# A change to a kernel

A Trainium2 kernel in raw Bass. Each change is traced through the code before it is run; then its result is given, and at the end why.

## The inputs

From the reference program:

~~~python
kernel_name = 'mk_xattn_ffn_d2_seqx_r4_0936c1'
~~~

The reference program's inputs, by name, type and shape:

~~~text
x: float32 [4, 512, 512]
ctx_2048: float32 [4, 1601, 512]
mask_BxS2_ik0: int32 [4, 1601]
L0_xattn_wq: float32 [512, 512]
L0_xattn_bq: float32 [512]
L0_xattn_wkv: float32 [1024, 512]
L0_xattn_bkv: float32 [1024]
L0_xattn_wp: float32 [512, 512]
L0_xattn_bp: float32 [512]
L0_ffn_W1: float32 [2048, 512]
L0_ffn_W2: float32 [512, 2048]
L1_xattn_Wq: float32 [512, 512]
L1_xattn_bq: float32 [512]
L1_xattn_Wk: float32 [512, 512]
L1_xattn_bk: float32 [512]
L1_xattn_Wv: float32 [512, 512]
L1_xattn_bv: float32 [512]
L1_xattn_Wo: float32 [512, 512]
L1_xattn_bo: float32 [512]
L1_xattn_ln_gamma: float32 [512]
L1_xattn_ln_beta: float32 [512]
L1_xattn_residual_scale: float32 []
L1_ffn_W_up: float32 [512, 512]
L1_ffn_W_down: float32 [512, 512]
L1_ffn_W_gate: float32 [8, 512]
L1_ffn_W_expert: float32 [512, 512]
~~~

## The kernel

This version passes the check below. Parts that the changes do not touch are left out, as marked.

~~~python
import math
from contextlib import ExitStack
from itertools import chain
import concourse.bass as bass
from concourse import mybir
F32 = mybir.dt.float32
F32R = mybir.dt.float32r
BF16 = mybir.dt.bfloat16
I32 = mybir.dt.int32
ALU = mybir.AluOpType
ACT = mybir.ActivationFunctionType
AX = mybir.AxisListType
P = 128
B, S, D, T, H, FF, NE = 4, 512, 512, 1601, 16, 2048, 8
DH = D // H
KT = D // P
RT = S // P
HPG = P // DH
NG = H // HPG
UNITS = B * NG
TT = -(-T // P)
TP = T + T % 2
TROWS = [min(P, T - P * i) for i in range(TT)]
# ... lines 24 to 30 left out
class Banks:
    def __init__(self, slots):
        self.slots, self.at, self.where = slots, -1, {}
        self.free, self.taken, self.turn = {s: None for s in slots}, {s: 0 for s in slots}, 0
    def take(self, key, among=None):
        self.turn += 1
        self.at = min(among or self.slots, key=lambda s: self.taken[s])
        self.taken[self.at] = self.turn
        self.where[key] = self.at
        return self.at, self.free[self.at]
    def freed_by(self, sem, value):
        self.free[self.at] = (sem, value)
class Chain:
    def __init__(self, sem):
        self.sem, self.n = sem, 0
# ... lines 46 to 61 left out
        self.rows, self.cols = sbuf("f0_rows0", [P, RT, D]), sbuf("f0_cols", [P, RT, D])
# ... lines 63 to 68 left out
        self.den, self.rec, self.two = (sbuf(f"sums_{name}", [P, SUMS]) for name in ("den", "rec", "two"))
# ... lines 70 to 77 left out
        self.rows, self.ahead, self.small, self.rec, self.delta = rows, ahead, small, rec, delta
# ... lines 79 to 87 left out
        self.on_pe, self.copy_acc, self.copy_den = on_pe, copy_acc, copy_den
# ... lines 89 to 101 left out
def build(nc, a, out):
    with ExitStack() as stack:
        V, A, M, G, Y = nc.vector, nc.scalar, nc.tensor, nc.gpsimd, nc.sync
# ... lines 105 to 135 left out
            def sem(name):
                mine.append(held.enter_context(nc.semaphore(f"{stage}_{name}")))
                return mine[-1]
# ... lines 139 to 166 left out
        def norm_on_dve(own, nm, rows, normed, turn, done, counted=None):
# ... lines 168 to 175 left out
            V.tensor_scalar(nm.ve[:], nm.mv[:, :, 1], EPS, None, ALU.add).then_inc(nm.var_ready, 1)
# ... lines 177 to 196 left out
        def invert_on_pool(own, cols, done):
# ... lines 198 to 201 left out
            G.tensor_tensor(cols.rec[:], cols.den[:], cols.rec[:], ALU.mult).then_inc(done, 1)
        def sums_of(dram, b):
            return dram[b * NG:(b + 1) * NG].rearrange("u j s -> (u j s)").rearrange("(p c) -> p c", c=SUMS)
        def load_inverses(dst, b, sem):
            for j in range(HPG):
                load(dst[j * DH:(j + 1) * DH, :, :], rec_d[b * NG:(b + 1) * NG, j, :].partition_broadcast(DH), sem)
        def turn_on_dve(own, win_max, pair, cols, columns, all_done):
# ... lines 209 to 213 left out
            V.tensor_reduce(cols[:, :, 97:104:2], pair[:], AX.X, ALU.add, negate=True).then_inc(columns, 1)
        def spread_on_dve(turned_columns, queries, done):
            for j in range(0, HPG, 2):
                V.tensor_copy(queries[96:128, j:j + 2, :],
                              turned_columns[96:128, :].unsqueeze(1).to_broadcast([DH, 2, S])).then_inc(done, 1)
# ... lines 219 to 242 left out
        G.affine_select(out=ident[:], in_=ident[:], compare_op=ALU.not_equal, fill=1.0,
                        base=0, pattern=[[-1, P]], channel_multiplier=1)
        V.memset(minus_half[:], -0.5)
        nc.all_engine_barrier()
        class SplitWeights:
# ... lines 248 to 251 left out
            def add(self, sbuf, name, dram, width, padded=None):
                n = dram.shape[0] // P
                hi = sbuf(f"{name}_hi", [P, n, padded or width], F32R)
                lo = sbuf(f"{name}_lo", [P, n, padded or width], F32R)
                for k in range(n):
                    for c in range(0, width, 512):
                        w = min(512, width - c)
                        self.tiles.append((dram[k * P:(k + 1) * P, c:c + w], hi[:, k, c:c + w], lo[:, k, c:c + w], w))
                return hi, lo
            def on_sp(self, j):
                src, _, _, w = self.tiles[j]
                i, before = j % len(self.stage), j - len(self.stage)
                if before >= 0 and before % self.turns:
                    Y.wait_ge(self.lo_pool, before // 2 + 1)
                elif before >= 0:
                    Y.wait_ge(self.lo_dve, before // self.turns + 1)
# ... lines 268 to 293 left out
        def kv_and_q_projection(context, rows, next_k, next_q, win_max):
            with ExitStack() as scope:
# ... lines 296 to 645 left out
                def dve_program():
# ... lines 647 to 729 left out
                    V.tensor_reduce(pick[96:128, :], ident[96:128, 96:104].rearrange("p (j two) -> p j two", two=2),
                                    AX.X, ALU.add).then_inc(picked, 1)
# ... lines 732 to 734 left out
                    for b in range(B):
# ... lines 736 to 746 left out
                        for n in range(2):
                            for g in range(NG):
# ... lines 749 to 751 left out
                                for c, (c0, cw) in enumerate(KCH):
                                    i = tile_index(b, n, g * len(KCH) + c)
                                    V.wait_ge(k_hi_done, k_index(b, n, g, c) + 1)
                                    V.scalar_tensor_tensor(
                                        out=kt_lo[s][:, c0:c0 + cw], in0=bank(kv_banks.where[i])[:, 0:cw],
                                        scalar=bk[n][:, g:g + 1], in1=f32(kt_hi[s][:, c0:c0 + cw]),
                                        op0=ALU.add, op1=ALU.subtract).then_inc(evicted, 1)
# ... lines 759 to 764 left out
                            for t, height in enumerate(TROWS):
# ... lines 766 to 770 left out
                                V.tensor_tensor(v_out[v % NV][0:height, :], bank(kv_banks.where[i])[0:height, :],
                                                bv[n][0:height, :], ALU.add).then_inc(evicted, 1)
# ... lines 773 to 790 left out
                def sp_program():
# ... lines 792 to 880 left out
                    for b in range(B):
# ... lines 882 to 884 left out
                        for n in range(2):
# ... lines 886 to 903 left out
                            for t, height in enumerate(TROWS):
# ... lines 905 to 920 left out
                pe_program()
                act_program()
                dve_program()
                pool_program()
                sp_program()
# ... lines 926 to 933 stand in the diff
                k_st = [*next_k, sbuf("k_st02", [P, HPG, TP], F32R)]
# ... lines 935 to 941 stand in the diff
                o_sb = sbuf("o_sb0", [P, RT, P])
                max_pair = sbuf("max_pair", [P, RT, HPG, 2])
                max_cols = sbuf("max_cols", [P, RT, P])
                own = Chain(sem("dve_own"))
                set_up, rows_set = sem("set_up"), sem("rows_set")
                kq_landed = [sem(f"kq_landed{s}") for s in range(NSLOT)]
# ... lines 948 to 953 stand in the diff
                turned_ps, turned = sem("turned_ps"), sem("turned")
                nm = Norm(sbuf, sem, "first")
                tables, o_landed, x_landed, row_max = sem("tables"), sem("o_landed"), sem("x_landed"), sem("row_max")
                o_coded, q_ps, q_turned = sem("o_coded"), sem("q_ps"), sem("q_turned")
                y_ps, y_done, normed = sem("y_ps"), sem("y_done"), sem("normed")
                score_banks, windows = Banks((0, 1, 7)), Banks((1, 2))
                window = lambda slot: psum[:, 2 * slot:2 * slot + 2, :]
                acc, den = bank(6), bank(7)
                def tile(u, t):
                    return u * TT + t
                def score(u, t, j):
                    return tile(u, t) * HPG + j
# ... lines 966 to 987 stand in the diff
                        vu, vt = divmod(i - LAG, TT)
                        yield (u, t) if u < UNITS else None, (vu, vt) if vu >= 0 else None
                def pe_program():
                    def max_of(u, i):
                        s, (j, r, c) = u % NSLOT, window_of(i)
                        slot, free = windows.take(("max", u, i))
# ... lines 994 to 1002 left out
                        windows.freed_by(max_done, max_window(u, i) + 1)
                    def turn(u):
                        slot, free = windows.take(("turn", u))
# ... lines 1006 to 1011 left out
                        windows.freed_by(turned, 2 * u)
                    def closing(u):
                        slot, free = windows.take(("close", u))
                        M.wait_ge(*free)
                        M.wait_ge(den_copied, u + 1)
# ... lines 1017 to 1021 left out
                        windows.freed_by(o_done, u + 1)
                    def scores(u, t, j):
                        s, rows = u % NSLOT, TROWS[t]
                        slot, free = score_banks.take(("score", u, t, j), among=(0, 1, 7) if three_banks(u, t) else (0, 1))
                        if free:
                            M.wait_ge(*free)
                        if u == 1 and t == j == 0:
                            M.wait_ge(rows_set, 32)
                        if u and t == 0 and j % 2 == 0:
                            M.wait_ge(turned, 2 * (u - 1) + j // 2 + 1)
# ... lines 1032 to 1037 stand in the diff
                            M.wait_ge(v_landed[u % 2], 32 * (u // 2 + 1))
                            if u:
                                M.wait_ge(acc_copied, u)
                        M.wait_ge(exp_done, score(u, t, HPG))
                        for j in range(HPG):
                            m = M.matmul(acc[j * DH:(j + 1) * DH, :], v_st[u % 2][0:rows, t, j * DH:(j + 1) * DH],
                                         pr[0:rows, j, :], start=(t == 0), stop=(t == TT - 1))
                        if t < pooled_tiles(u):
                            m.then_inc(tile_read, 1)
                            return
# ... lines 1048 to 1066 stand in the diff
                            windows.take(("quantised", half))
                            windows.freed_by(o_coded, 1)
                    def first_codes():
                        for half in range(2):
                            slot, free = windows.take(("codes", half))
# ... lines 1072 to 1075 left out
                            windows.freed_by(q_turned, half + 1)
                    def first_projection():
                        for half in range(2):
                            slot, free = windows.take(("first", half))
# ... lines 1080 to 1088 left out
                            windows.freed_by(y_done, 2 * half + 2)
                    for now, behind in steps():
                        coming = [(now[0] + 1, i) for i in windows_at(now[1])] if now and now[0] + 1 < UNITS else []
                        paired = now and three_banks(*now)
                        if now and not paired:
                            scores(*now, 0)
                        if coming:
                            max_of(*coming[0])
                        if paired:
                            scores(*now, 0)
                        if now:
                            scores(*now, 1)
                        if coming[1:]:
# ... lines 1102 to 1109 stand in the diff
                            if now[1] == TURN_AT and now[0] + 1 < UNITS:
                                turn(now[0] + 1)
                            if not paired:
                                scores(*now, 2)
                        if coming[2:]:
                            max_of(*coming[2])
                        if now:
                            if paired:
                                scores(*now, 2)
                            scores(*now, 3)
                            if now == (UNITS - 2, TURN_AT):
                                quantising()
                            if now == (UNITS - 1, CODES_AT):
                                first_codes()
                            if now == (UNITS - 1, ROWS_AT):
                                first_projection()
                    last_sum(UNITS - 1)
                    closing(UNITS - 1)
                def act_program():
                    def exps(u, t):
                        rows, i = TROWS[t], tile(u, t)
                        if i >= NPROBS:
# ... lines 1132 to 1138 stand in the diff
                                         bank(score_banks.where["score", u, t, j])[0:rows, :], ACT.Exp,
                                         scale=1.0 / ROOT).then_inc(exp_done, 1)
                    def copy_acc(u):
                        A.wait_ge(accumulated, u + 1)
                        if u:
                            A.wait_ge(closed_ps, u)
                        A.activation(acc_sb[:], acc, ACT.Copy).then_inc(acc_copied, 1)
                    def copy_den(u):
                        A.wait_ge(summed, u + 1)
                        A.activation(den_sb[:], den, ACT.Copy).then_inc(den_copied, 1)
                    for now, behind in steps():
                        if now:
# ... lines 1151 to 1158 stand in the diff
                        j, r, c = window_of(i)
                        V.wait_ge(max_ps, max_window(u, i) + 1)
                        V.tensor_reduce(win_max[:, r, j, c:c + 1], window(windows.where["max", u, i])[:, :, 0:MV],
                                        AX.XY, ALU.max).then_inc(max_done, 1)
                    def turn(u):
                        turn_on_dve(own, win_max, max_pair, max_cols, columns, (max_done, max_window(u + 1, 0)))
                    def spread(u):
                        V.wait_ge(turned_ps, u)
                        spread_on_dve(window(windows.where["turn", u])[:, 0, :], q_st[u % NSLOT], turned)
                    def closing(u):
# ... lines 1169 to 1172 left out
                        s = own.after(V.reciprocal(rec[:], ps[:, 1, 0:S:DH].rearrange("p (r j) -> p r j", j=HPG)))
# ... lines 1174 to 1176 left out
                        V.tensor_tensor(o_sb[:].rearrange("p r (j d) -> p (r j) d", d=DH),
                                        ps[:, 0, :].rearrange("p (n d) -> p n d", d=DH),
                                        rec[:].rearrange("p r j -> p (r j)").unsqueeze(2).to_broadcast([P, RT * HPG, DH]),
# ... lines 1180 to 1187 left out
                    def quantise():
# ... lines 1189 to 1198 left out
                        for half in range(2):
                            V.wait_ge(own.sem, s)
                            s = own.after(V.tensor_scalar(quantised(half), quantised(half), -127.0, MAGIC,
                                                          ALU.max, ALU.add))
# ... lines 1203 to 1212 left out
                    def first_rows():
                        V.wait_ge(tables, 16 * 3)
                        V.wait_ge(x_landed, 16)
                        for r in range(RT):
# ... lines 1217 to 1222 left out
                            s = own.after(V.tensor_tensor(y, y, first.bp[:], ALU.add))
                            V.wait_ge(own.sem, s)
                            V.tensor_tensor(first.rows[:, r, :], y, first.rows[:, r, :], ALU.add).then_inc(y_done, 1)
                    s = own.after(V.memset(max_cols[:], 0.0))
                    V.memset(ones[:], 1.0).then_inc(set_up, 1)
                    V.wait_ge(own.sem, s)
                    for now, behind in steps():
                        coming = [(now[0] + 1, i) for i in windows_at(now[1])] if now and now[0] + 1 < UNITS else []
                        for one in coming[:2]:
                            max_of(*one)
                        if now and now[0] and now[1] == close_at(now[0]):
                            closing(now[0] - 1)
                        for one in coming[2:]:
                            max_of(*one)
                        if now and now[1] == TURN_AT - 1 and now[0] + 1 < UNITS:
                            turn(now[0] + 1)
                        if now == (UNITS - 2, TURN_AT - 1):
                            first_maxima()
                        if now and now[1] == TURN_AT and now[0] + 1 < UNITS:
                            spread(now[0] + 1)
                        if now == (UNITS - 2, TURN_AT):
                            quantise()
                        if now == (UNITS - 1, CODES_AT):
                            first_codes()
                        if now == (UNITS - 1, ROWS_AT):
                            first_rows()
                            V.wait_ge(y_done, RT)
                            for _ in norm_on_dve(own, nm, first.rows, first.cols, 0, normed):
# ... lines 1251 to 1268 stand in the diff
                        s = u % NSLOT
                        for quarter in range(NQ):
                            rows = slice(quarter * DH, (quarter + 1) * DH)
                            load(k_st[s][rows, :, :], (k_hi, k_lo, k_hi)[quarter][0][u].rearrange("(j d) t -> d j t", d=DH),
                                 kq_landed[s])
                            load(q_st[s][rows, :, :], (q_hi, q_hi, q_lo)[quarter][0][u].rearrange("(j d) t -> d j t", d=DH),
                                 kq_landed[s])
                    def load_v(u):
                        v_src = v_rows[0][u // NG][:, (u % NG) * P:(u % NG + 1) * P]
                        load(v_st[u % 2][:, 0:TT - 1, :], v_src[0:(TT - 1) * P, :].rearrange("(t p) c -> p t c", p=P),
                             v_landed[u % 2])
                        load(v_st[u % 2][0:TROWS[-1], TT - 1, :], v_src[(TT - 1) * P:T, :], v_landed[u % 2])
# ... lines 1281 to 1285 left out
                    for s, v in enumerate(v_stored):
                        Y.wait_ge(v, 16 * len(range(s, B * 2 * TT, len(v_stored))))
                    for s in (1, 2):
                        load(k_st[s][96:128, :, :], k_st[0][96:128, :, :], rows_set)
                    for u in range(UNITS):
                        if u == 1:
                            clear_retired()
                        if u + 2 < UNITS:
                            if u + 2 >= NSLOT:
                                Y.wait_ge(scored, score(u, 0, 0))
                            load_kq(u + 2)
                        if u == UNITS - 2:
                            Y.wait_ge(scored, score(u, 0, 0))
                            load(first.cols[:], rows_of(o_rows_0, 0), o_landed)
                            load(first.rows[:], rows_of(x_in, 0), x_landed)
                            load(first.wt[:], wp_t_d, tables)
                            load(first.w_row[:], wp_row_d, tables)
                            load(first.bp[:], a["bp0"].partition_broadcast(P), tables)
                        if u:
                            if u + 1 < UNITS:
                                Y.wait_ge(accumulated, u)
                                load_v(u + 1)
                            store_o(u - 1)
                    store_o(UNITS - 1)
                pe_program()
                act_program()
                dve_program()
                pool_program()
                sp_program()
                close()
                return o_stored
        def ffn_0_and_q_projection_1(first, all_stored, early_k, x_hi, x_lo, v_view, mask_i, bound):
            with ExitStack() as scope:
# ... lines 1319 to 1349 left out
                f_read, summed, added, stored = sem("f_read"), sem("summed"), sem("added"), sem("stored")
# ... lines 1351 to 1359 left out
                def w1(h, f):
                    flat = early_k[h][:].rearrange("p j t -> p (j t)")
# ... lines 1362 to 1366 left out
                def pe_program():
                    def take(key):
                        slot, free = hidden.take(key)
                        if free:
                            M.wait_ge(*free)
                        return bank(slot)
# ... lines 1373 to 1439 left out
                    def second_half(b, f):
# ... lines 1441 to 1443 left out
                        if f == 0 and b:
                            M.wait_ge(added, b * RT)
                        for r in range(RT):
# ... lines 1447 to 1449 left out
                            if f == FT - 1:
                                m.then_inc(summed, 1)
# ... lines 1452 to 1572 left out
                def dve_program():
                    def projected(b):
                        now = rows[b % 2]
# ... lines 1576 to 1581 left out
                        for r in range(RT):
# ... lines 1583 to 1594 left out
                            V.tensor_tensor(now[:, r, :], now[:, r, :], y[r % 2][:], ALU.add).then_inc(y_done, 1)
# ... lines 1596 to 1604 left out
                    def queries(b):
                        V.wait_ge(added, (b + 1) * RT)
# ... lines 1607 to 1653 left out
                    def block_added(b, r):
                        V.wait_ge(summed, b * RT + r + 1)
                        V.tensor_tensor(rows[b % 2][:, r, :], bank(4 + r), rows[b % 2][:, r, :], ALU.add).then_inc(added, 1)
# ... lines 1657 to 1692 left out
                    V.wait_ge(added, B * RT)
# ... lines 1694 to 1711 left out
                def sp_program():
# ... lines 1713 to 1747 left out
                    for i in range(B * FT):
# ... lines 1749 to 1764 left out
                        if f == 4 and b:
                            Y.wait_ge(added, b * RT)
# ... lines 1767 to 1785 left out
                    Y.wait_ge(added, B * RT)
# ... lines 1787 to 1807 left out
        def attention_1(k_st, q_st, early_v, bound, cols, acc_sb, den_sb, carried, last, probs_at_end, beta, rows_given):
            n, NQ, NSLOT = 1, 4, 3
            POOLED = [0, 1, 3, 4, 6, 7, 9, 10]
            FIRST_SUM, W, NPROBS = 2, 2, 6
            HALVES = HPG // W
            HIGH_PARTS = {(UNITS - 1, TT * HALVES - 4): (0,), (UNITS - 1, TT * HALVES - 3): (1, 2), (UNITS - 1, TT * HALVES - 2): (3,)}
            PER_TURN, ACC_COPY, DEN_COPY, LAST_SUM = 3, (1, 0), (2, 2), 2
            VALUES = [[-2], [-1], [0, 1], [2], [3, 4], [5], [6, 7], [8], [9, 10]]
            TURNS, SUM_LATER = len(VALUES), TT - 3
            with ExitStack() as scope:
# ... lines 1818 to 1820 left out
                probs = [sbuf(f"probs{n}{i}", [P, HPG, S]) for i in range(NPROBS - 2)] + probs_at_end
                pooled = [last.delta, sbuf(f"pooled{n}1", [P, HPG, S])]
                ones = sbuf(f"ones{n}", [P, DH])
                acc, den = bank(6), bank(7)
                own = Chain(sem("pool_own"))
                set_up = sem("set_up")
                kq_landed = [sem(f"kq_landed{s}") for s in range(NSLOT)]
                v_landed = [sem(f"v_landed{s}") for s in range(2)]
                scored, clipped, exp_done = sem("scored"), sem("clipped"), sem("exp_done")
                tile_read, pool_added, summed = sem("tile_read"), sem("pool_added"), sem("summed")
                accumulated, acc_copied, den_copied = sem("accumulated"), sem("acc_copied"), sem("den_copied")
# ... lines 1832 to 1836 left out
                def tile(u, t):
                    return u * TT + t
                def score(u, t, half):
                    return tile(u, t) * HALVES + half
# ... lines 1841 to 1844 left out
                def pooled_tiles(u):
                    return POOLED if u < UNITS - 1 else POOLED[:-4]
                def adds(u):
                    return sum(len(pooled_tiles(v)) - 1 for v in range(u))
                def pool_reads(u, t):
                    return adds(u) + max(pooled_tiles(u).index(t), 1)
# ... lines 1851 to 1858 left out
                def values(u, t):
                    rows, pr = TROWS[t], probs[tile(u, t) % NPROBS]
                    if t == 0:
                        if u:
                            M.wait_ge(v_landed[u % 2], v_count(u))
                            M.wait_ge(acc_copied, u)
                    M.wait_ge(exp_done, score(u, t, HALVES))
# ... lines 1866 to 1868 left out
                    if t in pooled_tiles(u):
                        m.then_inc(tile_read, 1)
                    elif t == TT - 1:
                        m.then_inc(accumulated, 1)
                def sums(u, t):
                    if t not in pooled_tiles(u):
                        rows, pr = TROWS[t], probs[tile(u, t) % NPROBS]
                        if t == FIRST_SUM and u:
                            M.wait_ge(den_copied, u)
                        elif t == FIRST_SUM:
                            M.wait_ge(set_up, 1)
# ... lines 1880 to 1882 left out
                        m.then_inc(tile_read, 1)
                def last_sum(u):
                    M.wait_ge(pool_added, adds(u + 1))
                    for j in range(HPG):
                        m = M.matmul(den[j * DH:(j + 1) * DH, :], ones[:], pooled[u % 2][:, j, :],
                                     start=False, stop=True)
                    m.then_inc(summed, 1)
# ... lines 1890 to 1895 left out
                def pe_program():
                    def take(key):
                        slot, free = windows.take(key)
                        if free:
                            M.wait_ge(*free)
                        return psum[:, 2 * slot:2 * slot + 2, :]
# ... lines 1902 to 1924 left out
                def copy_acc(u):
                    A.wait_ge(accumulated, u + 1)
                    if u:
                        A.wait_ge(acc_stored, 16 * u)
                    A.activation(acc_sb[:], acc, ACT.Copy).then_inc(acc_copied, 1)
                def copy_den(u):
                    A.wait_ge(summed, u + 1)
                    if u:
                        A.wait_ge(den_stored, 16 * u)
                    A.activation(den_sb[:], den, ACT.Copy).then_inc(den_copied, 1)
                def act_program():
                    def exps(u, t, half):
                        rows, i = TROWS[t], tile(u, t)
                        dst = probs[i % NPROBS][0:rows, half * W:half * W + W, :]
                        A.wait_ge(clipped, score(u, t, half) + 1)
                        A.activation(dst, dst, ACT.Exp, scale=1.0 / ROOT).then_inc(exp_done, 1)
# ... lines 1941 to 1950 left out
                def dve_program():
                    def clip(u, t, half):
# ... lines 1953 to 1956 left out
                        if half == 0 and i >= NPROBS:
                            V.wait_ge(tile_read, i - NPROBS + 1)
                            pu, pt = divmod(i - NPROBS, TT)
                            if pt in pooled_tiles(pu):
                                V.wait_ge(pool_added, pool_reads(pu, pt))
                        V.wait_ge(scored, score(u, t, half) + 1)
# ... lines 1963 to 1967 left out
                    V.memset(ones[:], 1.0).then_inc(set_up, 1)
                    V.memset(cols.two[:], 2.0 - 1e-8).then_inc(set_up, 1)
                    for u, k, halves, _ in turns():
                        for half in halves:
                            clip(*half)
                        if k == 0 and inverting(u) is not None:
                            V.wait_ge(den_landed, 16 * (inverting(u) + 1))
                            V.reciprocal(cols.rec[:], cols.den[:]).then_inc(divided, 1)
# ... lines 1976 to 1979 left out
                def pool_program():
                    for u in range(UNITS):
                        for k in range(1, len(pooled_tiles(u))):
                            t = pooled_tiles(u)[k]
                            this = probs[tile(u, t) % NPROBS]
                            G.wait_ge(exp_done, score(u, t, HALVES))
                            if k == 1:
                                if u >= 2:
                                    G.wait_ge(summed, u - 1)
                                before = probs[tile(u, POOLED[0]) % NPROBS]
                            else:
                                G.wait_ge(pool_added, adds(u) + k - 1)
                                before = pooled[u % 2]
                            G.tensor_tensor(pooled[u % 2][:], before[:], this[:], ALU.add).then_inc(pool_added, 1)
                            if k == 2 and inverting(u) is not None:
                                if u == NG + 1:
                                    G.wait_ge(set_up, 2)
# ... lines 1997 to 2005 left out
                    for r in range(RT):
                        G.tensor_tensor(last.rows[:, r, :], last.rows[:, r, :], beta[:], ALU.add).then_inc(last.beta_added, 1)
# ... lines 2008 to 2010 left out
                def store_acc():
                    Y.wait_ge(acc_copied, UNITS)
                    store(o_t_1[UNITS - 1], acc_sb[:], last.stored)
                def store_den():
                    Y.wait_ge(acc_stored, 16 * (UNITS - 1))
                    Y.wait_ge(den_stored, 16 * (UNITS - 1))
                    Y.wait_ge(den_copied, UNITS)
                    store(den_d[UNITS - 1], den_sb[0:P:DH, :], last.stored)
                def sp_program():
# ... lines 2020 to 2033 left out
                    for u in range(UNITS):
# ... lines 2035 to 2037 left out
                        if u == 2:
                            Y.wait_ge(scored, score(1, 0, 0))
                            clear_retired()
                        if u + 1 < UNITS:
                            if u + 1 >= NSLOT:
                                Y.wait_ge(scored, score(u + 2 - NSLOT, 0, 0))
# ... lines 2044 to 2049 left out
                        if u == UNITS - 1:
                            Y.wait_ge(scored, score(u - 1, 0, 0))
                            Y.wait_ge(rec_stored, 16 * (B - 1))
                            next(last.ahead)
                        if u:
                            Y.wait_ge(accumulated, u)
# ... lines 2056 to 2059 left out
                            Y.wait_ge(acc_copied, u)
                            store(o_t_1[u - 1], acc_sb[:], acc_stored)
                            Y.wait_ge(den_copied, u)
# ... lines 2063 to 2068 left out
                    Y.wait_ge(scored, score(UNITS - 1, 0, 0))
# ... lines 2070 to 2082 left out
        def out_projection_and_ffn_1(sem, close, spare, w, cols, bo, gamma, beta, w_landed, rows_given, last, ending,
                                     load_half):
            with ExitStack() as scope:
# ... lines 2086 to 2112 left out
                down_ps, added = sem("down_ps"), sem("added")
# ... lines 2114 to 2116 left out
                def pe_program():
                    def take(key, among=None):
                        slot, free = banks.take(key, among)
                        if free:
                            M.wait_ge(*free)
                        return bank(slot)
# ... lines 2123 to 2252 left out
                def dve_program():
# ... lines 2254 to 2263 left out
                    def projected(b):
# ... lines 2265 to 2267 left out
                        for r in range(RT):
                            V.wait_ge(d_ps, b * RT + r + 1)
                            V.tensor_tensor(delta[:, r, :], bank(banks.where["d", b, r]), bo[:],
                                            ALU.add).then_inc(d_read, 1)
# ... lines 2272 to 2276 left out
                            if r == RT - 1:
                                V.tensor_scalar(nm.ve[:], nm.mv[:, :, 1], rs2[:, 0:1], EPS, ALU.mult,
                                                ALU.add).then_inc(nm.var_ready, 1)
# ... lines 2280 to 2299 left out
                        for r in range(RT + 1):
                            if r < RT:
                                V.scalar_tensor_tensor(out=x[:, r, :], in0=delta[:, r, :], scalar=nm.r[:, r:r + 1],
                                                       in1=x[:, r, :], op0=ALU.mult, op1=ALU.add).then_inc(x_done, 1)
# ... lines 2304 to 2328 left out
                    for b in range(B):
                        side = projected(b + 1) if b + 1 < B else iter(())
                        advance(side, 2)
                        for f in range(KT):
# ... lines 2333 to 2351 left out
                            if f == 2:
# ... lines 2353 to 2362 left out
                                if b == 0:
                                    V.wait_ge(den_landed, 16)
                                    V.reciprocal(cols.rec[:], cols.den[:]).then_inc(divided, 1)
# ... lines 2366 to 2368 left out
                        for r in range(RT):
                            V.wait_ge(ex_ps, b * RT + r + 1)
                            V.scalar_tensor_tensor(out=x[:, r, :], in0=bank(banks.where["ex", b, r]),
                                                   scalar=weight[:, r:r + 1], in1=x[:, r, :], op0=ALU.mult,
                                                   op1=ALU.add).then_inc(ex_read, 1)
                            advance(side, 3)
                        for r in range(RT):
# ... lines 2376 to 2378 left out
                            V.tensor_tensor(x[:, r, :], bank(banks.where["down", b, r]), x[:, r, :],
                                            ALU.add).then_inc(added, 1)
# ... lines 2381 to 2385 left out
                def pool_program():
# ... lines 2387 to 2395 left out
                    def given(b):
                        x = rows[b % 2]
                        G.wait_ge(x_landed[b % 2], 16 * (b // 2 + 1))
                        for r in range(RT):
                            G.tensor_tensor(x[:, r, :], x[:, r, :], beta[:], ALU.add).then_inc(beta_added, 1)
# ... lines 2401 to 2413 left out
                def sp_program():
# ... lines 2415 to 2438 left out
                    for b in range(B):
# ... lines 2440 to 2447 left out
                        Y.wait_ge(added, (b + 1) * RT)
# ... lines 2449 to 2561 left out
~~~

## The check

Each version is built for the chip and then run in the instruction-level simulator with its race detector on. The run must end, and the outputs must be finite and agree with the reference within bounds. A version can fail by a data race, a semaphore race, a deadlock, NaN or inf, wrong values, a read of memory that it has not written, or a refusal by the build. The simulator fills memory that was never written with NaN and refuses most reads of bytes that still belong to an earlier tile.

## Change 1, to the kernel above

~~~diff
--- before.py
+++ after.py
@@ -926,8 +926,8 @@
                 close()
                 return v_stored
         def attention_0(next_k, next_q, win_max, first, v_stored):
-            NQ, NSLOT, NPROBS, LAG, TURN_AT, WINDOWS = 3, 3, 8, 2, 11, 3
-            LAST_SUM, CODES_AT, ROWS_AT = 1, 3, 5
+            NQ, NSLOT, NPROBS, LAG, TURN_AT, WINDOWS = 3, 3, 9, 2, 11, 3
+            SUM_AT, CODES_AT, ROWS_AT = 5, 3, 7
             with ExitStack() as scope:
                 sbuf = allocator(scope)
                 sem, close = opened("b")
@@ -935,7 +935,7 @@
                 q_st = [*next_q, sbuf("q_st02", [P, HPG, S], F32R)]
                 v_st = [sbuf(f"v_st0{s}", [P, TT, P]) for s in range(2)]
                 probs = [sbuf(f"probs0{i}", [P, HPG, S]) for i in range(NPROBS)]
-                pooled = [sbuf(f"pooled0{i}", [P, HPG, S]) for i in range(2)]
+                pooled = sbuf("pooled0", [P, HPG, S])
                 ones = sbuf("ones0", [P, DH])
                 acc_sb, den_sb = sbuf("acc_sb0", [P, S]), sbuf("den_sb0", [P, S])
                 rec = sbuf("rec0", [P, RT, HPG])
@@ -948,6 +948,7 @@
                 v_landed = [sem(f"v_landed{s}") for s in range(2)]
                 scored, exp_done = sem("scored"), sem("exp_done")
                 tile_read, pool_added, summed = sem("tile_read"), sem("pool_added"), sem("summed")
+                pair_added = [sem(f"pair_added{i}") for i in range(2)]
                 accumulated, acc_copied, den_copied = sem("accumulated"), sem("acc_copied"), sem("den_copied")
                 closed_ps, o_done, o_stored = sem("closed_ps"), sem("o_done"), sem("o_stored")
                 max_ps, max_done, columns = sem("max_ps"), sem("max_done"), sem("columns")
@@ -966,22 +967,31 @@
                 def max_window(u, i):
                     return (u - 1) * HPG * RT * 2 + i
                 def three_banks(u, t):
-                    return 5 <= t < pooled_tiles(u) + LAG
+                    return t not in (SUM_AT, SUM_AT + 1) and t < pooled_tiles(u) + LAG
                 def window_of(i):
                     j, rest = divmod(i, RT * 2)
                     return j, rest // 2, rest % 2
                 def windows_at(t):
                     return range(min(t * WINDOWS, HPG * RT * 2), min((t + 1) * WINDOWS, HPG * RT * 2))
+                def pairs(u):
+                    return TT // 2 if u < UNITS - 1 else 4
                 def pooled_tiles(u):
-                    return 11 if u < UNITS - 1 else 7
+                    return TT if u < UNITS - 1 else 2 * pairs(u)
+                def pair(u, p):
+                    d = u * (TT // 2) + p
+                    return pair_added[d % 2], 16 * (d // 2 + 1)
+                def adds(u):
+                    return u * (TT // 2)
+                def added(u, p):
+                    return adds(u) + (max(p, 1) if p < TT // 2 - 1 else TT // 2)
+                def lone_added(u):
+                    return adds(u) + TT // 2 - 1
+                def sum_ready(u):
+                    return adds(u) + (TT // 2 if u < UNITS - 1 else pairs(u) - 1)
                 def close_at(u):
-                    return TURN_AT + 1 if u < UNITS - 2 else 4
+                    return TURN_AT + 1 if u < UNITS - 2 else SUM_AT + 1
                 def kq_count(u):
                     return 32 * NQ * (u // NSLOT + (u % NSLOT == 2))
-                def adds(u):
-                    return sum(pooled_tiles(v) - 1 for v in range(u))
-                def pool_reads(u, t):
-                    return adds(u) + max(t, 1)
                 def steps():
                     for i in range(UNITS * TT + LAG):
                         u, t = divmod(i, TT)
@@ -1032,6 +1042,10 @@
                         M.matmul(bank(slot)[0:rows, :], k_st[s][:, j, t * P:t * P + rows], q_st[s][:, j, :],
                                  start=True, stop=True).then_inc(scored, 1)
                         score_banks.freed_by(exp_done, score(u, t, j) + 1)
+                    def take_den(u):
+                        _, free = score_banks.take(("sum", u), among=(7,))
+                        M.wait_ge(*free)
+                        score_banks.freed_by(den_copied, u + 1)
                     def values(u, t):
                         rows, pr = TROWS[t], probs[tile(u, t) % NPROBS]
                         if t == 0:
@@ -1048,19 +1062,20 @@
                         if t == TT - 1:
                             m.then_inc(accumulated, 1)
                         if t == pooled_tiles(u):
-                            if u == 0:
-                                M.wait_ge(set_up, 1)
-                            _, free = score_banks.take(("sum", u), among=(7,))
-                            M.wait_ge(*free)
-                            score_banks.freed_by(den_copied, u + 1)
+                            take_den(u)
                         for j in range(HPG):
                             m = M.matmul(den[j * DH:(j + 1) * DH, :], ones[0:rows, :], pr[0:rows, j, :],
                                          start=(t == pooled_tiles(u)), stop=False)
                         m.then_inc(tile_read, 1)
                     def last_sum(u):
-                        M.wait_ge(pool_added, adds(u + 1))
+                        alone = pooled_tiles(u) == TT
+                        if alone:
+                            take_den(u)
+                        if u == 0:
+                            M.wait_ge(set_up, 1)
+                        M.wait_ge(pool_added, sum_ready(u))
                         for j in range(HPG):
-                            m = M.matmul(den[j * DH:(j + 1) * DH, :], ones[:], pooled[u % 2][:, j, :], start=False, stop=True)
+                            m = M.matmul(den[j * DH:(j + 1) * DH, :], ones[:], pooled[:, j, :], start=alone, stop=True)
                         m.then_inc(summed, 1)
                     def quantising():
                         for half in range(2):
@@ -1102,8 +1117,8 @@
                             max_of(*coming[1])
                         if behind:
                             values(*behind)
-                            if behind[1] == LAST_SUM and behind[0]:
-                                last_sum(behind[0] - 1)
+                        if now and now[0] and now[1] == SUM_AT:
+                            last_sum(now[0] - 1)
                         if now:
                             if now[0] and now[1] == close_at(now[0]):
                                 closing(now[0] - 1)
@@ -1132,7 +1147,12 @@
                             A.wait_ge(tile_read, i - NPROBS + 1)
                             pu, pt = divmod(i - NPROBS, TT)
                             if pt < pooled_tiles(pu):
-                                A.wait_ge(pool_added, pool_reads(pu, pt))
+                                if pt == TT - 1:
+                                    A.wait_ge(pool_added, lone_added(pu))
+                                elif pt % 2:
+                                    A.wait_ge(*pair(pu, pt // 2))
+                                else:
+                                    A.wait_ge(pool_added, added(pu, pt // 2))
                         for j in range(HPG):
                             A.wait_ge(scored, score(u, t, j) + 1)
                             A.activation(probs[i % NPROBS][0:rows, j, :],
@@ -1151,8 +1171,8 @@
                             exps(*now)
                         if behind and behind[1] == TT - 1:
                             copy_acc(behind[0])
-                        if behind and behind[1] == LAST_SUM and behind[0]:
-                            copy_den(behind[0] - 1)
+                        if now and now[0] and now[1] == SUM_AT:
+                            copy_den(now[0] - 1)
                     copy_den(UNITS - 1)
                 def dve_program():
                     def max_of(u, i):
@@ -1251,18 +1271,45 @@
                                 pass
                     closing(UNITS - 1)
                 def pool_program():
+                    def of(u, t):
+                        return probs[tile(u, t) % NPROBS]
+                    def flat(buffer):
+                        return buffer[:].rearrange("p j q -> p (j q)")
+                    def add_pair(u, p):
+                        d = u * (TT // 2) + p
+                        G.wait_ge(exp_done, score(u, 2 * p + 1, HPG))
+                        G.wait_ge(tile_read, tile(u, 2 * p) + 1)
+                        if d >= 2:
+                            G.wait_ge(pair_added[d % 2], 16 * (d // 2))
+                        G.dma_start(flat(of(u, 2 * p)), flat(of(u, 2 * p + 1)),
+                                    accum_op=ALU.add).then_inc(pair_added[d % 2], 16)
+                    def add(u, p):
+                        if p == 1:
+                            if u:
+                                G.wait_ge(summed, u)
+                            G.wait_ge(*pair(u, 0))
+                            before = of(u, 0)
+                        else:
+                            G.wait_ge(pool_added, added(u, p) - 1)
+                            before = pooled
+                        G.wait_ge(*pair(u, p))
+                        G.tensor_tensor(pooled[:], before[:], of(u, 2 * p)[:], ALU.add).then_inc(pool_added, 1)
+                    def add_lone(u):
+                        rows = TROWS[TT - 1]
+                        G.wait_ge(exp_done, score(u, TT - 1, HPG))
+                        G.wait_ge(pool_added, lone_added(u) - 1)
+                        G.tensor_tensor(pooled[0:rows, :, :], pooled[0:rows, :, :], of(u, TT - 1)[0:rows, :, :],
+                                        ALU.add).then_inc(pool_added, 1)
                     for u in range(UNITS):
-                        for k in range(1, pooled_tiles(u)):
-                            G.wait_ge(exp_done, score(u, k, HPG))
-                            if k == 1:
-                                if u >= 2:
-                                    G.wait_ge(summed, u - 1)
-                                before = probs[tile(u, 0) % NPROBS]
-                            else:
-                                G.wait_ge(pool_added, adds(u) + k - 1)
-                                before = pooled[u % 2]
-                            G.tensor_tensor(pooled[u % 2][:], before[:], probs[tile(u, k) % NPROBS][:],
-                                            ALU.add).then_inc(pool_added, 1)
+                        if u:
+                            add_lone(u - 1)
+                            add(u - 1, pairs(u - 1) - 1)
+                        add_pair(u, 0)
+                        add_pair(u, 1)
+                        for p in range(1, pairs(u) - 1):
+                            add_pair(u, p + 1)
+                            add(u, p)
+                    add(UNITS - 1, pairs(UNITS - 1) - 1)
                     root_on_pool(nm, 0)
                 def sp_program():
                     def load_kq(u):
~~~

### Trace

1. The diff, hunk by hunk.
- Constants: `NPROBS` 8 to 9; `LAST_SUM` removed; `SUM_AT` = 5; `ROWS_AT` 5 to 7.
- `pooled`: two buffers become one.
- New semaphores `pair_added[0..1]`.
- Helpers: `three_banks`, `pairs`, `pooled_tiles`, `pair`, `adds`, `added`, `lone_added`, `sum_ready`, `close_at`; `pool_reads` goes.
- `take_den` claims bank 7.
- `values`: the `set_up` wait leaves; the claim of bank 7 becomes `take_den`.
- `last_sum`: may claim bank 7, `start=alone`, waits `sum_ready`.
- PE loop: `last_sum` is keyed on `now[1] == SUM_AT`.
- ACT `exps`: three kinds of wait before a `probs` slot is reused.
- ACT loop: `copy_den` moves to `SUM_AT`.
- Pool: accumulating DMAs add odd tiles into even tiles; `add` and `add_lone` build `pooled`.

2. Numbers. D=512 and H=16 give DH=32, HPG=4, NG=4, UNITS=16. T=1601 gives TT=13, and `TROWS[12]` = 1601-1536 = 65. Hence `pairs(u)` is 6 for u<15 and 4 for u=15; `pooled_tiles(u)` is 13 for u<15 and 8 for u=15.

3. Space. A `probs` buffer is 4*512*4 = 8192 bytes per partition, as is one `pooled`. One is added and one removed, so growth is zero.

4. The new operand kind. `G.dma_start(flat(...), flat(...), accum_op=ALU.add)` is SBUF to SBUF. The Trainium skill's DMA page ties accumulate to the GpSimd path, and this is issued there. Each row is 2048 contiguous elements on 128 partitions, the listed CCE maximum on trn2. Legal on the printed facts.

5. Is the accumulate ordered against other accesses? The DMA page warns that a write to the destination between its read and its write is lost. For d=0 the waits are `exp_done >= score(0,1,4)` = 8, covering tiles 0 and 1, and `tile_read >= 1`, so PE has read tile 0. The source, tile 1, may still be read by PE, but both are reads. Pair d=2 waits `pair_added[0] >= 16`, so one semaphore never carries two DMAs in flight. Closed by `if d >= 2`.

6. Pool counts for unit 0. The body issues pairs 0, 1, 2, then add 1, pair 3, add 2, pair 4, add 3, pair 5, add 4: `pool_added` = 4. At u=1 comes `add_lone(0)`, which waits `lone_added(0)-1` = 4 and raises it to 5. Then `add(0,5)` waits `added(0,5)-1` = 5 and raises it to 6, equal to `sum_ready(0)`. For u=15, adds 1, 2, 3 lead from 90 to 93 = `sum_ready(15)`. The counts agree.

7. ACT slot reuse. Tile i=9 reuses slot 0 of tile (0,0): `tile_read >= 1` and `pool_added >= added(0,0)` = 1, which is add 1, its reader. Tile i=10 reuses slot 1: `pair(0,0)` = (`pair_added[0]`, 16), the DMA that read it. Tile i=11 reuses tile (0,2): `pool_added >= 1`, add 1 again, whose second operand is that tile. A middle case, i=21, reuses tile (0,12): `lone_added(0)` = 5. Each wait names the last reader.

8. `values` with the new `pooled_tiles`. The unchanged lines are
`if t < pooled_tiles(u):` / `m.then_inc(tile_read, 1)` / `return`,
followed in the diff's context by `if t == TT - 1:` / `m.then_inc(accumulated, 1)`.
Before the change `pooled_tiles` was 11 or 7, so t=12 always passed the early return and signalled `accumulated`, then `tile_read` on the den matmul. Now for u=0, t=12: 12 < 13 holds, `tile_read` is raised, and the function returns. Does anything else raise `accumulated` for units 0 to 14? Within this stage the printed increments of `accumulated` are only that one line; the hunk that edits `values` does not move it. The PE's code between the value matmul and the return is printed in full. So `accumulated` stays 0 until values(15,12), where 12 >= 8.

9. Who waits on it? `steps()` gives at i=14 now=(1,1), behind=(0,12). On ACT, `exps(1,1)` is followed by `copy_acc(0)`, which does `A.wait_ge(accumulated, 1)`. The semaphore is 0, so the ACT queue stops there, before tile (1,2).

10. Can PE reach values(15,12) without ACT? At i=15, now=(1,2), behind=(1,0). `values(1,0)` has t=0 and u=1, so it does `M.wait_ge(acc_copied, 1)`. The only printed raise of `acc_copied` in this stage is the activation in `copy_acc`, which ACT has not issued. PE stops. Even without that wait, PE would soon wait on `exp_done` for tile (1,2), which ACT never computes. The cycle is ACT on `accumulated`, raised by PE far later, and PE on `acc_copied`, raised by ACT. SP joins it: at u=1 it does `Y.wait_ge(accumulated, u)` before `load_v(2)`. No schedule escapes, since each queue is held in program order.

11. Could something surface earlier? The bank 7 rule now lets unit 0 use bank 7 from t=0; `three_banks(0,0)` is true. Within the stage its reuse is guarded by `exp_done` through `freed_by`. Any earlier stage's use of bank 7 ends behind left-out lines and is not judged. `take_den(0)` belongs to now=(1,5), beyond the stop at (1,2), so neither it nor `start=alone` is reached.

12. The moved `set_up` wait. `ones` is now first read by PE in `last_sum(0)`, which carries `if u == 0: M.wait_ge(set_up, 1)`. That holds. `last_sum` for u<15 covers `pooled` only; rows 65 to 127 of tile 12 are not read, since `add_lone` slices `0:rows`. No NaN enters.

13. Weighing. The pair DMA and the slot waits are consistent, so no data race shows in the printed lines. The lost `accumulated` signal is certain on every schedule, and it stops ACT, PE and SP early in unit 1, before any output of this stage's later units. The forecast is a deadlock: with `pooled_tiles(u)` = TT the early `return` swallows `m.then_inc(accumulated, 1)` for the first fifteen units.

Verdict before the run: it deadlocks (chance of passing: 3 in 100).

### Result

The version deadlocked.

~~~text
DeadlockException: Deadlock detected!
simulate(): machine quiescent with 18 timeline(s) still parked — deadlock:
  core 0 I-10735: parked on SemWait { wait: SyncWait { sync_type: semaphore, id: 177, ant_name: Some("b_accumulated"), wait_mode: sem_ge_imm, wait_value: Some(1), wait_reg: None }, receive_overhead_ns: 8 }
  core 0 I-12836: parked on SemWait { wait: SyncWait { sync_type: semaphore, id: 183, ant_name: Some("b_max_ps"), wait_mode: sem_ge_imm, wait_value: Some(41), wait_reg: None }, receive_overhead_ns: 7 }
  core 0 I-14051: parked on SemWait { wait: SyncWait { sync_type: semaphore, id: 172, ant_name: Some("b_tile_read"), wait_mode: sem_ge_imm, wait_value: Some(14), wait_reg: None }, receive_overhead_ns: 8 }
[cut]
~~~

## Trying a fix

Steps 8 to 10 found this: `b_accumulated` parked at 1 is `copy_acc(0)`. `b_tile_read` 14 is Pool's `add_pair(1, 0)`, tile(1,0)+1; `b_max_ps` 41 is DVE's window 8 of unit 2, behind PE's stop in `values(1, 0)`. The list is cut. The repair waits on `tile_read`, which already counts that matmul.

~~~diff
--- before.py
+++ after.py
@@ -1160,5 +1160,5 @@
                                          scale=1.0 / ROOT).then_inc(exp_done, 1)
                     def copy_acc(u):
-                        A.wait_ge(accumulated, u + 1)
+                        A.wait_ge(tile_read, tile(u, TT))
                         if u:
                             A.wait_ge(closed_ps, u)
@@ -1351,5 +1351,5 @@
                         if u:
                             if u + 1 < UNITS:
-                                Y.wait_ge(accumulated, u)
+                                Y.wait_ge(tile_read, tile(u, 0))
                                 load_v(u + 1)
                             store_o(u - 1)
~~~

Every tile raises `tile_read` once, in PE order, so 13(u+1) follows the last value matmul of unit u; in unit 15 it follows the sum matmul too. ACT and SP then advance, with no second increment on one matmul. The slot, pair and sum counts balance through unit 15. Risks are a left-out wait on `accumulated`, the earlier use of bank 7 and the accumulating DMAs, which later units have not yet exercised. Chance of passing: 77 in 100.

The patched version passed the check.

The run confirms that `tile_read` serves both waits through unit 15; the patched version was not run on a chip. It cures the fault. In unit 15 alone `copy_acc` now also waits for the sum matmul after the last value matmul. `m.then_inc(accumulated, 1)` stays, with no printed wait in this stage, and could go if no left-out line waits on it. "`b_accumulated` parked at 1 is `copy_acc(0)`" is likely, not certain: SP's wait at u = 1 has the same value.

## Why change 1 failed

The deciding rule comes from the code: each wait needs an increment that can be reached before it. Before the change, `pooled_tiles(u)` was 11 or 7, both at most 12, so t = 12 passed the early return and raised `accumulated` in every unit. A chip would hang too, since the Trainium skill's page on debugging hangs lists unsatisfiable semaphore waits as a cause; that was not run.

The trace in hindsight. Step 8 decided it, by carrying t = 12 through the early return; steps 9 and 10, which hold on a recount, closed the cycle. Step 6's counts hold too: `pool_added` ends unit 0 at 6 and unit 15 at 93.

Step 11 left bank 7's earlier use to left-out lines. The patched version keeps the same bank choice, the pair DMAs and the single `pooled` buffer, and passes the simulator. The trace named no second fault, and the run shows none.

To carry over. When a change raises a bound tested by an early return, list every semaphore increment below that return and check that each wait on it still has a source for every unit.
